# A change to a kernel

A Trainium2 kernel in Tile. Each change is traced through the code before it is run; then its result is given, and at the end why.

## The kernel

This version passes the check below. Lines that stand in the diff are not repeated here, as marked.

~~~python
from contextlib import ExitStack
import concourse.bass as bass
import concourse.tile as tile
from concourse import mybir
# ... lines 5 to 10 stand in the diff
ALU = mybir.AluOpType
AX = mybir.AxisListType
LN_EPS = 1e-5
TOPK = 4
ROUTE_SCALE = 2.5
@with_exitstack
def kernel_body(
    ctx: ExitStack,
    tc: tile.TileContext,
    x: bass.AP,
    WsT: bass.AP,
    bs: bass.AP,
    WiT: bass.AP,
    bi: bass.AP,
    WoT: bass.AP,
    bo: bass.AP,
    WgT: bass.AP,
    bg: bass.AP,
    ln_w: bass.AP,
    ln_b: bass.AP,
    AT: bass.AP,
    gwT: bass.AP,
    gb: bass.AP,
    w13T: bass.AP,
    w2T: bass.AP,
    w13sT: bass.AP,
    w2sT: bass.AP,
    out: bass.AP,
):
    nc = tc.nc
    B, S, D = x.shape
    N = AT.shape[0]
    E = gwT.shape[1]
    I = w2T.shape[1]
    P = 128
    NC = D // P
    NG = 4
    J = B * S // (NG * P)
# ... lines 49 to 60 stand in the diff
    const = ctx.enter_context(tc.tile_pool(name="const", bufs=1))
    keep = ctx.enter_context(tc.tile_pool(name="keep", bufs=4))
    work = ctx.enter_context(tc.tile_pool(name="work", bufs=2))
    small = ctx.enter_context(tc.tile_pool(name="small", bufs=1))
    ps_gu = ctx.enter_context(tc.tile_pool(name="ps_gu", bufs=2, space=bass.MemoryType.PSUM))
    ps_y = ctx.enter_context(tc.tile_pool(name="ps_y", bufs=2, space=bass.MemoryType.PSUM))
    ps_t = ctx.enter_context(tc.tile_pool(name="ps_t", bufs=3, space=bass.MemoryType.PSUM))
    ps_r = ctx.enter_context(tc.tile_pool(name="ps_r", bufs=1, space=bass.MemoryType.PSUM))
    dram = ctx.enter_context(tc.tile_pool(name="dram", bufs=1, space=bass.MemoryType.DRAM))
    def quarter(t, g):
        half = S // 2
# ... lines 72 to 78 stand in the diff
    nc.scalar.activation(warm, warm, AF.Silu)
    xn = {0: load_x(0, keep, "xn")}
    lnw = const.tile([P, NC, 1], F32, name="lnw")
# ... lines 82 to 88 stand in the diff
    wiw = const.tile([P, NC, N], F32, name="wiw")
    nc.scalar.dma_start(out=wiw, in_=WiT.rearrange("(c p) n -> p c n", p=P))
    brow = const.tile([1, D + 2 * N], F32, name="brow")
    nc.scalar.dma_start(out=brow[:, 0:D], in_=bg)
    nc.scalar.dma_start(out=brow[:, D : D + N], in_=bs)
    nc.scalar.dma_start(out=brow[:, D + N : D + 2 * N], in_=bi)
    gbb = const.tile([P, E], F32, name="gbb")
    nc.scalar.dma_start(out=gbb, in_=gb.broadcast_to([P, E]))
    xn[1] = load_x(1, keep, "xn")
    w13s = const.tile([P, NC, 2 * I], F32, name="w13s")
    nc.scalar.dma_start(out=w13s, in_=w13sT.rearrange("(c p) f -> p c f", p=P))
    w2s = const.tile([P, D], F32, name="w2s")
    nc.scalar.dma_start(out=w2s, in_=w2sT)
    w13 = const.tile([P, E, NC, 2 * I], F32, name="w13")
    w2 = const.tile([P, E, D], F32, name="w2")
    a_bd = const.tile([P, P], F32, name="a_bd")
    nc.gpsimd.memset(a_bd, 0.0)
    wob = const.tile([P, D], F32, name="wob")
    for g in range(NG):
        nc.scalar.dma_start(out=a_bd[32 * g : 32 * g + N, 32 * g : 32 * g + N], in_=AT)
        nc.scalar.dma_start(out=wob[32 * g : 32 * g + N, :], in_=WoT)
        nc.scalar.dma_start(out=wob[32 * g + ONE : 32 * g + ONE + 1, :], in_=bo)
    for e in range(0, E, 4):
        for c in range(NC):
            nc.sync.dma_start(
                out=w13[:, e : e + 4, c, :],
                in_=w13T[e : e + 4, c * P : (c + 1) * P, :].rearrange("e p f -> p e f"),
            )
        nc.sync.dma_start(
            out=w2[:, e : e + 4, :], in_=w2T[e : e + 4].rearrange("e p f -> p e f")
        )
    ident = const.tile([P, P], F32, name="ident")
    make_identity(nc, ident)
    ones = const.tile([P, P], F32, name="ones")
    nc.gpsimd.memset(ones, 1.0)
    neg_half = const.tile([P, J], F32, name="neg_half")
    nc.gpsimd.memset(neg_half, -0.5)
    iota_i = const.tile([P, E], I32, name="iota_i")
    nc.gpsimd.iota(iota_i, pattern=[[1, E]], base=0, channel_multiplier=0)
    iota = const.tile([P, 1, E], F32, name="iota")
    nc.vector.tensor_copy(iota[:, 0, :], iota_i)
# ... lines 130 to 140 stand in the diff
    iota_p = const.tile([P, 1], F32, name="iota_p")
# ... lines 142 to 150 stand in the diff
    nc.vector.tensor_add(raw[:, :, D + E : CAT], raw[:, :, D + E : CAT], wiw)
    nc.vector.tensor_add(brow[:, D : D + N], brow[:, D : D + N], brow[:, D + N : D + 2 * N])
    wcat = const.tile([P, NC, CAT], F32, name="wcat")
    for c in range(NC):
# ... lines 155 to 161 stand in the diff
    pb = ps_t.tile([P, 512], F32, tag="xt", name="pb")
    for lo, w, at in ((0, D, 0), (D + E, N, D)):
        for c in range(NC):
            nc.tensor.matmul(
                pb[:, at : at + w], lhsT=lnb_r[:, c, :], rhs=raw[:, c, lo : lo + w],
                start=(c == 0), stop=False,
            )
        nc.tensor.matmul(
            pb[:, at : at + w], lhsT=ones[0:1, :], rhs=brow[:, at : at + w], start=False, stop=True
        )
    nc.vector.tensor_copy(bcat, pb[:, 0 : D + N])
    gate, hhs, sc = {}, {}, {}
    def prepare(g):
        st = small.tile([P, J, 6], F32, tag="st", name=f"st_{g}")
        mv = small.tile([P, J, 2], F32, tag="mv", name=f"mv_{g}")
        v2 = small.tile([P, J], F32, tag="v2", name=f"v2_{g}")
        rs = small.tile([P, J], F32, tag="rs", name=f"rs_{g}")
        rs2 = small.tile([P, J], F32, tag="rs2", name=f"rs2_{g}")
        for j in range(J):
            nc.vector.bn_stats(st[:, j, :], xn[g][:, j, :])
            nc.vector.bn_aggr(mv[:, j, :], st[:, j, :])
        nc.vector.tensor_scalar_add(v2, mv[:, :, 1], LN_EPS)
        nc.gpsimd.tensor_tensor(rs, v2, neg_half, ALU.pow)
        nc.vector.tensor_mul(v2, rs, rs)
        nc.vector.tensor_mul(v2, v2, mv[:, :, 1])
        nc.vector.tensor_scalar_add(v2, v2, LN_EPS)
        nc.gpsimd.tensor_tensor(rs2, v2, neg_half, ALU.pow)
        gate[g] = keep.tile([P, J, D], F32, tag="gate", name=f"gate_{g}")
        sm = small.tile([P, J, E + N], F32, tag="sm", name=f"sm_{g}")
        for j in range(J):
            nc.vector.tensor_scalar(
                xn[g][:, j, :], xn[g][:, j, :], mv[:, j, 0:1], rs[:, j : j + 1],
                ALU.subtract, ALU.mult,
# ... lines 195 to 201 stand in the diff
            for c in range(NC):
                for j in (jj, jj + 1):
                    nc.tensor.transpose(
                        pt[:, c * T + (j - jj) * P : c * T + (j - jj + 1) * P],
                        xn[g][:, j, c * P : (c + 1) * P],
                        ident,
                    )
            xnT = work.tile([P, NC, T], F32, tag="xnT", name=f"xnT_{g}_{jj}", bufs=3)
            nc.scalar.copy(xnT, pt.rearrange("p (c t) -> p c t", c=NC))
            for j in (jj, jj + 1):
                pc = ps_y.tile([P, 512], F32, tag="y", name=f"pc_{g}_{j}")
                for c in range(NC):
                    nc.tensor.matmul(
                        pc[:, 0:CAT], lhsT=xnT[:, c, (j - jj) * P : (j - jj + 1) * P],
                        rhs=wcat[:, c, :], start=(c == 0), stop=(c == NC - 1),
                    )
                nc.vector.scalar_tensor_tensor(
                    gate[g][:, j, :], pc[:, 0:D], rs2[:, j : j + 1], bcat[:, 0:D],
                    ALU.mult, ALU.add,
                )
                nc.scalar.copy(sm[:, j, :], pc[:, D:CAT])
            gu = ps_gu.tile([P, 2, T], F32, tag="gu", name=f"gus_{g}_{jj}")
            for i in range(2):
                for c in range(NC):
                    nc.tensor.matmul(
                        gu[:, i, :], lhsT=w13s[:, c, i * I : (i + 1) * I], rhs=xnT[:, c, :],
                        start=(c == 0), stop=(c == NC - 1),
                    )
            hh = hhs[g][:, jj * P : (jj + 2) * P]
            nc.scalar.activation(hh, gu[:, 0, :], AF.Silu)
            nc.vector.tensor_mul(hh, gu[:, 1, :], hh)
# ... lines 233 to 241 stand in the diff
        nc.vector.tensor_mul(us, sm[:, :, E : E + N], rs2.unsqueeze(2).broadcast_to([P, J, N]))
        nc.vector.tensor_add(
            u_tok[:, :, g, 0:N], us,
# ... lines 245 to 277 stand in the diff
        nc.tensor.matmul(pr[:, 0:E], lhsT=before, rhs=rows, start=True, stop=True)
        nc.tensor.matmul(pr[:, E : 2 * E], lhsT=ones, rhs=rows, start=True, stop=True)
        ci = small.tile([P, E], I32, tag="ci", name=f"ci_{h}")
        nc.vector.tensor_scalar_add(ci, pr[:, E : 2 * E], float(P - 1))
        nc.vector.tensor_single_scalar(ci, ci, P.bit_length() - 1, op=ALU.logical_shift_right)
        nt = small.tile([P, E], F32, tag="nt", name=f"nt_{h}")
        nc.vector.tensor_copy(nt, ci)
        end = small.tile([P, 1, E], F32, tag="end", name=f"end_{h}")
        nc.vector.tensor_tensor_scan(end[:, 0, :], ones[:, 0:E], nt, 0.0, ALU.mult, ALU.add)
        off = small.tile([P, E, 1], F32, tag="off", name=f"off_{h}")
        nc.vector.tensor_sub(off[:, :, 0], end[:, 0, :], nt)
        nc.vector.scalar_tensor_tensor(
# ... lines 290 to 354 stand in the diff
        )
# ... lines 356 to 372 stand in the diff
    end1 = const.tile([P, CH], F32, name="end1")
    miss = const.tile([P, 1], F32, name="miss")
    n_miss = const.tile([1, 1], I32, name="n_miss")
    per = P // CH
    def at(t, s):
        return t[:, s % J, s // J :: per]
    def gather_u():
        for jj in range(0, J, 4):
            pu = ps_t.tile([P, 512], F32, tag="xt", name=f"pu_{jj}")
            for j in range(jj, jj + 4):
                nc.tensor.transpose(
                    pu[:, (j - jj) * P : (j - jj + 1) * P],
                    U[:, j, :],
                    ident,
                )
            nc.vector.tensor_copy(U[:, jj : jj + 4, :], pu.rearrange("p (j t) -> p j t", j=4))
    def run(first):
        for s in range(L):
            if first and s == 0:
                nc.scalar.activation(at(H, 0), at(U, 0), AF.Tanh)
                continue
            pr = ps_r.tile([P, CH], F32, tag="rec", name="pr")
            nc.tensor.matmul(
                pr, lhsT=a_bd, rhs=(h_in if s == 0 else at(H, s - 1)), start=True, stop=True
            )
            hs = small.tile([P, CH], F32, tag="hs", name="hs", bufs=2)
            nc.vector.tensor_add(hs, pr, at(U, s))
            nc.scalar.activation(at(H, s), hs, AF.Tanh)
            if s % 4 == 3:
                yield
    def hand_on():
        end = at(H, L - 1)
        nc.vector.tensor_copy(h_in[:, 1:CH], end[:, 0 : CH - 1])
        for g in (1, 3):
            nc.vector.tensor_copy(
                h_in[32 * g : 32 * (g + 1), 0:1], end[32 * (g - 1) : 32 * g, CH - 1 : CH]
            )
    def recurrence():
        gather_u()
        nc.gpsimd.memset(h_in, 0.0)
        yield
        yield from run(True)
        hand_on()
        nc.vector.tensor_copy(end1, at(H, L - 1))
        yield from run(False)
        ne = small.tile([P, CH], F32, tag="ne", name="ne")
        nc.vector.tensor_tensor(ne, end1, at(H, L - 1), ALU.not_equal)
        nc.vector.tensor_reduce(miss, ne, AX.X, ALU.add)
        pn = ps_r.tile([P, CH], F32, tag="rec", name="pn")
        nc.tensor.matmul(pn[0:1, 0:1], lhsT=miss, rhs=ones[:, 0:1], start=True, stop=True)
        nc.vector.tensor_copy(n_miss, pn[0:1, 0:1])
    def general():
        r = nc.values_load(
            n_miss[0:1, 0:1], min_val=0, max_val=P * CH,
            skip_runtime_bounds_check_because="a count of P * CH comparisons",
        )
# ... lines 429 to 450 stand in the diff
                    in_offset=bass.IndirectOffsetOnAxis(
# ... lines 452 to 457 stand in the diff
                    nc.tensor.transpose(pt[:, c, i, :], xr[:, i, c * P : (c + 1) * P], ident)
            xT[t] = work.tile([P, NC, 2, P], F32, tag="xT", name=f"xT_{h}_{t}")
            nc.scalar.copy(xT[t], pt)
        def first(t):
            gu = ps_gu.tile([P, 2, 2 * I], F32, tag="gu", name=f"gu_{h}_{t}")
            for i in range(2):
                for c in range(NC):
                    nc.tensor.matmul(
                        gu[:, i, :], lhsT=xT[t][:, c, i, :],
                        rhs=w13[:, bass.ds(eid[t + i], 1), c, :],
                        start=(c == 0), stop=(c == NC - 1),
                    )
            hh = work.tile([P, 2, I], F32, tag="hh", name=f"hh_{h}_{t}")
            nc.scalar.activation(hh, gu[:, :, 0:I], AF.Silu)
            nc.vector.tensor_mul(hh, gu[:, :, I : 2 * I], hh)
            hid[t] = hh
        def turn(t):
            ph = ps_t.tile([P, 2, P], F32, tag="xt", name=f"ph_{h}_{t}")
            for i in range(2):
                nc.tensor.transpose(ph[:, i, :], hid[t][:, i, :], ident)
            hid[t] = work.tile([P, 2, P], F32, tag="hT", name=f"hT_{h}_{t}")
            nc.vector.tensor_copy(hid[t], ph)
        def second(t):
            y = ps_y.tile([P, 2, D], F32, tag="y", name=f"y_{h}_{t}")
            for i in range(2):
                nc.tensor.matmul(
# ... lines 484 to 521 stand in the diff
                nc.tensor.matmul(
                    po[:, b, :], lhsT=H[32 * g : 32 * g + ONE + 1, j + b, :],
                    rhs=wob[32 * g : 32 * g + ONE + 1, :], start=True, stop=True,
                )
            o = gate[g][:, j : j + 2, :]
            nc.vector.scalar_tensor_tensor(o, o, 1.0, po, ALU.add, ALU.mult)
            nc.vector.scalar_tensor_tensor(
                o, o, 0.5, xm, ALU.mult, ALU.add
            )
            py = ps_y.tile([P, 2, D], F32, tag="y", name=f"ysh_{g}_{j}")
            for b in range(2):
                nc.tensor.matmul(
                    py[:, b, :], lhsT=hhs[g][:, (j + b) * P : (j + b + 1) * P], rhs=w2s,
                    start=True, stop=True,
                )
# ... lines 537 to 549 stand in the diff
                        ins.ins, sins.name,
                        mybir.DependencyInfo(
                            mybir.DependencyClass.Sync, mybir.DependencyReason.DATA
                        ),
                        reason="all results of the half are scattered",
                    )
                for k in range(TOPK):
                    nc.vector.scalar_tensor_tensor(
                        yt[:, b, :], y4[:, k, :], wk[h][:, jt, k : k + 1], yt[:, b, :],
                        ALU.mult, ALU.add,
                    )
            nc.scalar.activation(yt, yt, AF.Silu)
            nc.vector.tensor_mul(yt, o, yt)
            nc.vector.tensor_add(xr, yt, xr)
# ... lines 564 to 596 stand in the diff
    import concourse.bacc as _bacc
    import concourse.tile as _tile
    from concourse import mybir as _mybir
    from concourse.bass_utils import run_bass_kernel_spmd as _run
    def arr(name):
        return _np.asarray(inputs[name])
    laid = {
        "x": arr("L0_attn_x"),
        "WsT": arr("L0_attn_Ws").T,
        "bs": arr("L0_attn_bs")[None, :],
        "WiT": arr("L0_attn_Wi").T,
        "bi": arr("L0_attn_bi")[None, :],
        "WoT": arr("L0_attn_Wo").T,
        "bo": arr("L0_attn_bo")[None, :],
        "WgT": arr("L0_attn_Wg").T,
        "bg": arr("L0_attn_bg")[None, :],
        "ln_w": arr("L0_attn_ln_w")[:, None],
        "ln_b": arr("L0_attn_ln_b")[:, None],
        "AT": arr("L0_attn_A").T,
        "gwT": arr("L0_ffn_gate_w").T,
        "gb": arr("L0_ffn_gate_b")[None, :],
        "w13T": arr("L0_ffn_w13").transpose(0, 2, 1),
        "w2T": arr("L0_ffn_w2").transpose(0, 2, 1),
        "w13sT": arr("L0_ffn_w13_s").T,
        "w2sT": arr("L0_ffn_w2_s").T,
    }
    nc = _bacc.Bacc("TRN2", target_bir_lowering=False, num_devices=1)
    arrays, args = {}, []
    for name, v in laid.items():
        a = _np.ascontiguousarray(v)
        arrays[f"in_{name}_dram"] = a
        args.append(nc.dram_tensor(f"in_{name}_dram", a.shape, _mybir.dt.from_np(a.dtype), kind="ExternalInput").ap())
    for i, (shape, dtype) in enumerate(_OUTS):
        dt = _mybir.dt.from_np(_np.dtype(dtype))
        args.append(nc.dram_tensor(f"out_{i}_dram", shape, dt, kind="ExternalOutput").ap())
    with _tile.TileContext(nc) as tc:
        kernel_body(tc, *args)
    r = _run(nc, [arrays], core_ids=[0])
    got = tuple(r.results[0][f"out_{i}_dram"] for i in range(len(_OUTS)))
    return got[0]
~~~

## The check

Each version is built for the chip and then run in the instruction-level simulator with its race detector on. The run must end, and the outputs must be finite and agree with the reference within bounds. A version can fail by a data race, a semaphore race, a deadlock, NaN or inf, wrong values, a read of memory that it has not written, or a refusal by the build. The simulator fills memory that was never written with NaN and refuses most reads of bytes that still belong to an earlier tile. Tile gives a tile its slot at its first write; tiles of one tag take their slots in the order in which the code first writes them, while other ready work may be reordered; a deadlock over slots is found when the kernel is built. The race detector takes semaphore waits and drains, with what follows from them, as order. Queue order serves between TensorE's matmuls and transposes, except in the row-tile case below; on another engine it does not order a compute instruction's write after an earlier compute instruction's read, whatever the distance. It also counts as data races, when nothing orders them, two engines on one PSUM bank and 32-partition quadrant, reads included; two matmuls from different row tiles of one tiling mode into one bank and quadrant; and two Pool instructions in which different Q7 cores both read or both write the same 16 partitions, the cores being counted from each operand's start partition. A wait on an engine's compute instruction covers its earlier compute instructions. Most reads of SBUF or PSUM bytes last written under another tensor's name are refused, padding included.

## Change 1, to the kernel above

~~~diff
--- before.py
+++ after.py
@@ -5,6 +5,7 @@
 from concourse.masks import make_identity, make_upper_triangular
 from concourse._compat import with_exitstack
 F32 = mybir.dt.float32
+BF16 = mybir.dt.bfloat16
 I32 = mybir.dt.int32
 U32 = mybir.dt.uint32
 AF = mybir.ActivationFunctionType
@@ -49,12 +50,14 @@
     L = 32
     CH = P * J // L
     T = 2 * P
-    NH = 2
-    QH = NG // NH
-    JT = QH * J
-    NT = JT * TOPK + E - 1
-    NT += NT % 2
-    RH = QH * P * J
+    PARTS = ((0,), (1, 2), (3,))
+    PART = {g: p for p, gs in enumerate(PARTS) for g in gs}
+    JT = [len(gs) * J for gs in PARTS]
+    RP = [len(gs) * J * P for gs in PARTS]
+    NT = [jt * TOPK + E for jt in JT]
+    MT = [40, 74, 40]
+    JM, NM, RM = max(JT), max(NT), max(RP)
+    BITS = 6
     CAT = D + E + N
     ONE = N
     assert B == 2 and NC == 2 and I == P and J == 8 and N == 16
@@ -72,7 +75,8 @@
         return t[g // 2, (g % 2) * half : (g % 2 + 1) * half, :].rearrange("(p j) d -> p j d", j=J)
     def load_x(g, pool, name):
         t = pool.tile([P, J, D], F32, tag=name, name=f"{name}_{g}", bufs=2)
-        nc.sync.dma_start(out=t, in_=quarter(x, g))
+        for j in range(0, J, 2):
+            nc.sync.dma_start(out=t[:, j : j + 2, :], in_=quarter(x, g)[:, j : j + 2, :])
         return t
     warm = const.tile([P, 1], F32, name="warm")
     nc.vector.memset(warm, 0.0)
@@ -82,7 +86,7 @@
     nc.scalar.dma_start(out=lnw, in_=ln_w.rearrange("(c p) o -> p c o", p=P))
     lnb = const.tile([P, NC, 1], F32, name="lnb")
     nc.scalar.dma_start(out=lnb, in_=ln_b.rearrange("(c p) o -> p c o", p=P))
-    raw = const.tile([P, NC, CAT], F32, name="raw")
+    raw = work.tile([P, NC, CAT], F32, tag="y4", name="raw")
     nc.scalar.dma_start(out=raw[:, :, 0:D], in_=WgT.rearrange("(c p) e -> p c e", p=P))
     nc.scalar.dma_start(out=raw[:, :, D : D + E], in_=gwT.rearrange("(c p) e -> p c e", p=P))
     nc.scalar.dma_start(out=raw[:, :, D + E : CAT], in_=WsT.rearrange("(c p) n -> p c n", p=P))
@@ -130,11 +134,18 @@
     iota_s = const.tile([P, P], F32, name="iota_s")
     nc.gpsimd.iota(iota_s, pattern=[[1, P]], base=0, channel_multiplier=0,
                    allow_small_or_imprecise_dtypes=True)
-    val = const.tile([P, JT, TOPK], F32, name="val")
-    nc.gpsimd.iota(val, pattern=[[TOPK * P * J, QH], [TOPK, J], [1, TOPK]], base=1,
-                   channel_multiplier=TOPK * J, allow_small_or_imprecise_dtypes=True)
-    spare = const.tile([P, NT], F32, name="spare")
-    nc.gpsimd.iota(spare, pattern=[[P, NT]], base=TOPK * RH + 1, channel_multiplier=1,
+    vali = const.tile([P, 2, JM * TOPK], I32, name="vali")
+    for i in range(2):
+        nc.gpsimd.iota(vali[:, i, :], pattern=[[TOPK * P * J, JM // J], [TOPK, J], [1, TOPK]],
+                       base=1, channel_multiplier=TOPK * J)
+    nc.vector.tensor_single_scalar(vali[:, 0, :], vali[:, 0, :], BITS, op=ALU.logical_shift_right)
+    nc.vector.tensor_single_scalar(
+        vali[:, 1, :], vali[:, 1, :], (1 << BITS) - 1, op=ALU.bitwise_and
+    )
+    val = const.tile([P, 2, JM * TOPK], BF16, name="val")
+    nc.vector.tensor_copy(val, vali)
+    spare = const.tile([P, NM], F32, name="spare")
+    nc.gpsimd.iota(spare, pattern=[[P, NM]], base=0, channel_multiplier=1,
                    allow_small_or_imprecise_dtypes=True)
     iota_pi = const.tile([P, 1], I32, name="iota_pi")
     nc.gpsimd.iota(iota_pi, pattern=[[1, 1]], base=0, channel_multiplier=1)
@@ -142,9 +153,11 @@
     nc.vector.tensor_copy(iota_p, iota_pi)
     before = const.tile([P, P], F32, name="before")
     make_upper_triangular(nc, before, diag=False)
-    going = const.tile([P, E, JT], F32, name="going")
-    nc.gpsimd.memset(going, 1.0)
-    nc.gpsimd.memset(going[:, :, 0:1], 0.0)
+    going = {}
+    for n in sorted(set(JT)):
+        going[n] = const.tile([P, E, n], F32, name=f"going_{n}")
+        nc.gpsimd.memset(going[n], 1.0)
+        nc.gpsimd.memset(going[n][:, :, 0:1], 0.0)
     u_tok = const.tile([P, J, NG, 32], F32, name="u_tok")
     nc.gpsimd.memset(u_tok, 0.0)
     nc.gpsimd.memset(u_tok[:, :, :, ONE : ONE + 1], 40.0)
@@ -155,7 +168,7 @@
         nc.vector.tensor_scalar_mul(wcat[:, c, 0:D], raw[:, c, 0:D], lnw[:, c, :])
         nc.vector.tensor_copy(wcat[:, c, D : D + E], raw[:, c, D : D + E])
         nc.vector.tensor_scalar_mul(wcat[:, c, D + E : CAT], raw[:, c, D + E : CAT], lnw[:, c, :])
-    lnb_r = const.tile([P, NC, P], F32, name="lnb_r")
+    lnb_r = work.tile([P, NC, P], F32, tag="yrow", name="lnb_r", bufs=3)
     for c in range(NC):
         nc.vector.tensor_scalar_mul(lnb_r[:, c, :], ones, lnb[:, c, :])
     bcat = const.tile([P, D + N], F32, name="bcat")
@@ -195,7 +208,8 @@
             )
         hhs[g] = keep.tile([P, J * P], F32, tag="hhs", name=f"hhs_{g}")
         nc.sync.dma_start(
-            out=xs[g // QH].rearrange("(g p j) d -> p g j d", g=QH, j=J)[:, g % QH], in_=xn[g]
+            out=xs[PART[g]].rearrange("(g p j) d -> p g j d", p=P, j=J)[:, PARTS[PART[g]].index(g)],
+            in_=xn[g],
         )
         for jj in range(0, J, 2):
             pt = ps_t.tile([P, 512], F32, tag="xt", name=f"pt_{g}_{jj}")
@@ -233,9 +247,9 @@
             if jj == J - 2 and g + 2 < NG:
                 xn[g + 2] = load_x(g + 2, keep, "xn")
             yield
-        h, r = g // QH, (g % QH) * J
-        if g % QH == 0:
-            sc[h] = small.tile([P, JT, E], F32, tag="sc", name=f"sc_{h}")
+        h, r = PART[g], PARTS[PART[g]].index(g) * J
+        if r == 0:
+            sc[h] = small.tile([P, JT[h], E], F32, tag="sc", name=f"sc_{h}")
         nc.scalar.activation(sc[h][:, r : r + J, :], sm[:, :, 0:E], AF.Tanh, scale=0.5)
         nc.scalar.activation(gate[g], gate[g], AF.Tanh, scale=0.5)
         us = small.tile([P, J, N], F32, tag="us", name=f"us_{g}")
@@ -245,33 +259,33 @@
             bcat[:, D : D + N].unsqueeze(1).broadcast_to([P, J, N]),
         )
         yield
-    wk, texp, rows_in, rows_out = {}, {}, {}, {}
+    wk, texp, used, rows_in, rows_out = {}, {}, {}, {}, {}
     def route(h):
-        s = sc[h]
+        s, jt, ntile = sc[h], JT[h], NT[h]
         nc.vector.tensor_scalar(s, s, 0.5, 0.5, ALU.mult, ALU.add)
-        bia = small.tile([P, JT, E], F32, tag="bia", name=f"bia_{h}")
-        nc.vector.tensor_add(bia, s, gbb.unsqueeze(1).broadcast_to([P, JT, E]))
-        m8 = small.tile([P, JT, 8], F32, tag="m8", name=f"m8_{h}")
-        i8 = small.tile([P, JT, 8], U32, tag="i8", name=f"i8_{h}")
-        for j in range(JT):
+        bia = small.tile([P, jt, E], F32, tag="bia", name=f"bia_{h}")
+        nc.vector.tensor_add(bia, s, gbb.unsqueeze(1).broadcast_to([P, jt, E]))
+        m8 = small.tile([P, jt, 8], F32, tag="m8", name=f"m8_{h}")
+        i8 = small.tile([P, jt, 8], U32, tag="i8", name=f"i8_{h}")
+        for j in range(jt):
             nc.vector.max(m8[:, j, :], bia[:, j, :])
             nc.vector.max_index(i8[:, j, :], m8[:, j, :], bia[:, j, :])
-        f8 = small.tile([P, JT, 8, 1], F32, tag="f8", name=f"f8_{h}")
+        f8 = small.tile([P, jt, 8, 1], F32, tag="f8", name=f"f8_{h}")
         nc.vector.tensor_copy(f8[:, :, :, 0], i8)
-        oh = work.tile([P, JT, TOPK, E], F32, tag="y4", name=f"oh_{h}")
+        oh = work.tile([P, jt, TOPK, E], F32, tag="y4", name=f"oh_{h}")
         for k in range(TOPK):
             nc.vector.tensor_tensor(
-                oh[:, :, k, :], f8[:, :, k, :].broadcast_to([P, JT, E]),
-                iota.broadcast_to([P, JT, E]), ALU.is_equal,
+                oh[:, :, k, :], f8[:, :, k, :].broadcast_to([P, jt, E]),
+                iota.broadcast_to([P, jt, E]), ALU.is_equal,
             )
         yield
-        mask = small.tile([P, E, JT], F32, tag="mask", name=f"mask_{h}")
+        mask = small.tile([P, E, jt], F32, tag="mask", name=f"mask_{h}")
         nc.vector.tensor_reduce(mask, oh.rearrange("p j k e -> p e j k"), AX.X, ALU.add)
         rows = small.tile([P, E], F32, tag="rows", name=f"rows_{h}")
         nc.vector.tensor_reduce(rows, mask, AX.X, ALU.add)
-        pos = small.tile([P, E, JT], F32, tag="pos", name=f"pos_{h}")
+        pos = small.tile([P, E, jt], F32, tag="pos", name=f"pos_{h}")
         nc.vector.tensor_tensor_scan(
-            pos.rearrange("p e j -> p (e j)"), going.rearrange("p e j -> p (e j)"),
+            pos.rearrange("p e j -> p (e j)"), going[jt].rearrange("p e j -> p (e j)"),
             mask.rearrange("p e j -> p (e j)"), 0.0, ALU.mult, ALU.add,
         )
         pr = ps_t.tile([P, 512], F32, tag="xt", name=f"pr_{h}")
@@ -290,65 +304,69 @@
             off[:, :, 0], off[:, :, 0], float(P), pr[:, 0:E], ALU.mult, ALU.add
         )
         nc.vector.scalar_tensor_tensor(
-            pos, pos, -1.0, off.broadcast_to([P, E, JT]), ALU.add, ALU.add
-        )
-        tmp = work.tile([P, JT, TOPK, E], F32, tag="y4", name=f"tmp_{h}")
+            pos, pos, -1.0, off.broadcast_to([P, E, jt]), ALU.add, ALU.add
+        )
+        tmp = work.tile([P, jt, TOPK, E], F32, tag="y4", name=f"tmp_{h}")
         nc.vector.tensor_mul(
-            tmp, oh, pos.rearrange("p e j -> p j e").unsqueeze(2).broadcast_to([P, JT, TOPK, E])
-        )
-        sf = small.tile([P, JT, TOPK], F32, tag="sf", name=f"sf_{h}")
+            tmp, oh, pos.rearrange("p e j -> p j e").unsqueeze(2).broadcast_to([P, jt, TOPK, E])
+        )
+        sf = small.tile([P, jt, TOPK], F32, tag="sf", name=f"sf_{h}")
         nc.vector.tensor_reduce(sf, tmp, AX.X, ALU.add)
-        slot = small.tile([P, JT * TOPK], I32, tag="slot", name=f"slot_{h}")
+        slot = small.tile([P, jt * TOPK], I32, tag="slot", name=f"slot_{h}")
         nc.vector.tensor_copy(slot, sf.rearrange("p j k -> p (j k)"))
-        sa = small.tile([P, JT * TOPK, 1], I32, tag="sa", name=f"sa_{h}")
+        sa = small.tile([P, jt * TOPK, 1], I32, tag="sa", name=f"sa_{h}")
         nc.vector.tensor_single_scalar(
             sa[:, :, 0], slot, P.bit_length() - 1, op=ALU.logical_shift_right
         )
-        fa = small.tile([P, JT * TOPK, 1], F32, tag="fa", name=f"fa_{h}")
+        fa = small.tile([P, jt * TOPK, 1], F32, tag="fa", name=f"fa_{h}")
         nc.vector.tensor_copy(fa, sa)
-        fb = small.tile([P, JT * TOPK, 1], F32, tag="fb", name=f"fb_{h}")
+        fb = small.tile([P, jt * TOPK, 1], F32, tag="fb", name=f"fb_{h}")
         nc.vector.scalar_tensor_tensor(
             fb[:, :, 0], fa[:, :, 0], -float(P), sf.rearrange("p j k -> p (j k)"),
             ALU.mult, ALU.add,
         )
         ptab = ps_r.tile([P, 512], F32, tag="rec", name=f"ptab_{h}")
         C = 4
-        for c0 in range(0, JT * TOPK, C):
-            hot_b = work.tile([P, C, P], F32, tag="hot_b", name=f"hot_b_{h}_{c0}")
+        for c0 in range(0, jt * TOPK, C):
+            hot_b = work.tile([P, C, P], BF16, tag="hot_b", name=f"hot_b_{h}_{c0}")
             nc.vector.tensor_tensor(
                 hot_b, fb[:, c0 : c0 + C, :].broadcast_to([P, C, P]),
                 iota_s.unsqueeze(1).broadcast_to([P, C, P]), ALU.is_equal,
             )
-            hot_a = work.tile([P, C, NT], F32, tag="hot_a", name=f"hot_a_{h}_{c0}")
+            hot_a = work.tile([P, C, ntile], BF16, tag="hot_a", name=f"hot_a_{h}_{c0}")
             nc.vector.tensor_tensor(
-                hot_a, fa[:, c0 : c0 + C, :].broadcast_to([P, C, NT]),
-                iota_s[:, 0:NT].unsqueeze(1).broadcast_to([P, C, NT]), ALU.is_equal,
-            )
-            nc.vector.tensor_mul(
-                hot_a, hot_a,
-                val.rearrange("p j k -> p (j k)")[:, c0 : c0 + C].unsqueeze(2)
-                .broadcast_to([P, C, NT]),
-            )
+                hot_a, fa[:, c0 : c0 + C, :].broadcast_to([P, C, ntile]),
+                iota_s[:, 0:ntile].unsqueeze(1).broadcast_to([P, C, ntile]), ALU.is_equal,
+            )
+            hot_v = work.tile([P, C, 2, ntile], BF16, tag="hot_v", name=f"hot_v_{h}_{c0}")
+            for i in range(2):
+                nc.vector.tensor_mul(
+                    hot_v[:, :, i, :], hot_a,
+                    val[:, i, c0 : c0 + C].unsqueeze(2).broadcast_to([P, C, ntile]),
+                )
             for c in range(C):
                 nc.tensor.matmul(
-                    ptab[:, 0:NT], lhsT=hot_b[:, c, :], rhs=hot_a[:, c, :],
-                    start=(c0 + c == 0), stop=(c0 + c == JT * TOPK - 1),
+                    ptab[:, 0 : 2 * ntile], lhsT=hot_b[:, c, :],
+                    rhs=hot_v[:, c, :, :].rearrange("p i t -> p (i t)"),
+                    start=(c0 + c == 0), stop=(c0 + c == jt * TOPK - 1),
                 )
             if c0 % 16 == 12:
                 yield
-        tab = small.tile([P, NT], F32, tag="tab", name=f"tab_{h}")
-        nc.vector.tensor_scalar(tab, ptab[:, 0:NT], -1.0, 0.0, ALU.add, ALU.max)
-        rows_in[h] = keep.tile([P, NT], I32, tag="rows_in", name=f"rows_in_{h}")
-        nc.vector.tensor_copy(rows_in[h], tab)
+        tab = small.tile([P, ntile], F32, tag="tab", name=f"tab_{h}")
+        nc.vector.tensor_copy(tab, ptab[:, ntile : 2 * ntile])
+        nc.vector.scalar_tensor_tensor(
+            tab, ptab[:, 0:ntile], float(1 << BITS), tab, ALU.mult, ALU.add
+        )
+        rows_in[h] = keep.tile([P, ntile], I32, tag="rows_in", name=f"rows_in_{h}", bufs=2)
+        nc.vector.tensor_scalar(rows_in[h], tab, -1.0, 0.0, ALU.add, ALU.max)
         nc.vector.tensor_single_scalar(
             rows_in[h], rows_in[h], TOPK.bit_length() - 1, op=ALU.logical_shift_right
         )
-        free = small.tile([P, NT], F32, tag="free", name=f"free_{h}")
-        nc.vector.scalar_tensor_tensor(free, ptab[:, 0:NT], 0.0, spare, ALU.is_equal, ALU.mult)
-        rows_out[h] = keep.tile([P, NT], I32, tag="rows_out", name=f"rows_out_{h}")
-        nc.vector.scalar_tensor_tensor(
-            rows_out[h], ptab[:, 0:NT], -1.0, free, ALU.add, ALU.add
-        )
+        free = small.tile([P, ntile], F32, tag="free", name=f"free_{h}")
+        nc.vector.tensor_scalar_add(free, spare[:, 0:ntile], float(TOPK * RP[h] + 1))
+        nc.vector.scalar_tensor_tensor(free, tab, 0.0, free, ALU.is_equal, ALU.mult)
+        rows_out[h] = keep.tile([P, ntile], I32, tag="rows_out", name=f"rows_out_{h}", bufs=2)
+        nc.vector.scalar_tensor_tensor(rows_out[h], tab, -1.0, free, ALU.add, ALU.add)
         te = small.tile([P, E], F32, tag="te", name=f"te_{h}")
         nc.vector.tensor_tensor(
             te, iota_p.broadcast_to([P, E]), end[:, 0, :], ALU.is_ge
@@ -356,17 +374,20 @@
         tf = small.tile([P, 1], F32, tag="tf", name=f"tf_{h}")
         nc.vector.tensor_reduce(tf, te, AX.X, ALU.add)
         pe = ps_t.tile([P, 512], F32, tag="xt", name=f"pe_{h}")
-        nc.tensor.matmul(pe[0:1, 0:NT], lhsT=tf, rhs=ident[:, 0:NT], start=True, stop=True)
-        texp[h] = keep.tile([1, NT], I32, tag="texp", name=f"texp_{h}")
-        nc.vector.tensor_scalar_min(texp[h], pe[0:1, 0:NT], float(E - 1))
-        wk[h] = keep.tile([P, JT, TOPK], F32, tag="wk", name=f"wk_{h}")
-        nc.vector.tensor_mul(tmp, oh, s.unsqueeze(2).broadcast_to([P, JT, TOPK, E]))
+        nc.tensor.matmul(pe[0:1, 0:ntile], lhsT=tf, rhs=ident[:, 0:ntile], start=True, stop=True)
+        used[h] = keep.tile([1, 1], I32, tag="used", name=f"used_{h}")
+        nc.vector.tensor_copy(used[h], end[0:1, 0, E - 1 : E])
+        texp[h] = keep.tile([1, ntile], I32, tag="texp", name=f"texp_{h}")
+        nc.vector.tensor_scalar_min(texp[h], pe[0:1, 0:ntile], float(E - 1))
+        wk[h] = keep.tile([P, jt, TOPK], F32, tag="wk", name=f"wk_{h}")
+        nc.vector.tensor_mul(tmp, oh, s.unsqueeze(2).broadcast_to([P, jt, TOPK, E]))
         nc.vector.tensor_reduce(wk[h], tmp, AX.X, ALU.add)
-        den = small.tile([P, JT], F32, tag="den", name=f"den_{h}")
+        den = small.tile([P, jt], F32, tag="den", name=f"den_{h}")
         nc.vector.tensor_reduce(den, wk[h], AX.X, ALU.add)
         nc.vector.reciprocal(den, den)
         nc.vector.tensor_scalar_mul(den, den, ROUTE_SCALE)
-        nc.vector.tensor_mul(wk[h], wk[h], den.unsqueeze(2).broadcast_to([P, JT, TOPK]))
+        nc.vector.tensor_mul(wk[h], wk[h], den.unsqueeze(2).broadcast_to([P, jt, TOPK]))
+        yield
     U = u_tok.rearrange("p j g n -> p j (g n)")
     H = const.tile([P, J, P], F32, name="H")
     h_in = const.tile([P, CH], F32, name="h_in")
@@ -429,22 +450,23 @@
         with tc.If(r > 0):
             with tc.For_i(0, 2 * CH, 1):
                 hand_on()
-                for _ in run(False):
-                    pass
+                all_of(run(False))
+        yield
     def experts(h):
+        n_tiles = MT[h]
         PE = [mybir.EngineType.PE]
         AHEAD = 8
-        eid, xT, hid = {}, {}, {}
+        eid, xrow, xT, hid = {}, {}, {}, {}
         def load(t):
             if t % AHEAD == 0:
-                n = min(AHEAD, NT - t)
+                n = min(AHEAD, n_tiles - t)
                 _, got = nc.values_load_multi_w_load_instructions(
                     texp[h][0:1, t : t + n], engines=PE, min_val=0, max_val=E - 1,
                     skip_runtime_bounds_check_because="a sum of comparisons, at most E - 1",
                 )
                 for i in range(n):
                     eid[t + i] = got[i]
-            xr = work.tile([P, 2, D], F32, tag="xrow", name=f"xrow_{h}_{t}", bufs=3)
+            xr = work.tile([P, 2, D], F32, tag="xrow", name=f"xrow_{h}_{t}", bufs=4)
             for i in range(2):
                 nc.gpsimd.indirect_dma_start(
                     out=xr[:, i, :], out_offset=None, in_=xs[h],
@@ -452,6 +474,9 @@
                         ap=rows_in[h][:, t + i : t + i + 1], axis=0
                     ),
                 )
+            xrow[t] = xr
+        def turn_in(t):
+            xr = xrow[t]
             pt = ps_t.tile([P, NC, 2, P], F32, tag="xt", name=f"xt_{h}_{t}")
             for c in range(NC):
                 for i in range(2):
@@ -484,38 +509,75 @@
                     y[:, i, :], lhsT=hid[t][:, i, :], rhs=w2[:, bass.ds(eid[t + i], 1), :],
                     start=True, stop=True,
                 )
-            yr = work.tile([P, 2, D], F32, tag="yrow", name=f"yrow_{h}_{t}")
+            yr = work.tile([P, 2, D], F32, tag="yrow", name=f"yrow_{h}_{t}", bufs=3)
             nc.vector.tensor_copy(yr, y)
             for i in range(2):
-                ins = nc.gpsimd.indirect_dma_start(
-                    out=ys[h],
-                    out_offset=bass.IndirectOffsetOnAxis(
-                        ap=rows_out[h][:, t + i : t + i + 1], axis=0
-                    ),
-                    in_=yr[:, i, :], in_offset=None,
-                )
-                tc.declare_no_dep(ins.ins, group=f"scatter{h}", reason="rows differ")
-                tc.add_to_no_dep_group(f"scatter{h}", ins.ins)
-                scattered[h].append(ins.ins)
-        for t in range(0, NT + 6, 2):
-            if t < NT:
-                load(t)
-            if 0 <= t - 2 < NT:
-                first(t - 2)
-            if 0 <= t - 4 < NT:
-                turn(t - 4)
-            if 0 <= t - 6 < NT:
-                second(t - 6)
+                scatter(h, t + i, yr[:, i, :])
+        for t in range(0, n_tiles + 8, 2):
+            for lag, stage in ((0, load), (2, turn_in), (4, first), (6, turn), (8, second)):
+                if 0 <= t - lag < n_tiles:
+                    stage(t - lag)
             yield
+    def rest(h):
+        r = nc.values_load(
+            used[h][0:1, 0:1], min_val=0, max_val=NT[h],
+            skip_runtime_bounds_check_because="a sum of tile counts, at most NT",
+        )
+        with tc.If(r > MT[h]):
+            for t in range(MT[h], NT[h]):
+                _, got = nc.values_load_multi_w_load_instructions(
+                    texp[h][0:1, t : t + 1], engines=[mybir.EngineType.PE], min_val=0, max_val=E - 1,
+                    skip_runtime_bounds_check_because="a sum of comparisons, at most E - 1",
+                )
+                e = got[0] if isinstance(got, (list, tuple)) else got
+                xr = small.tile([P, D], F32, tag="r_row", name=f"r_row_{h}_{t}")
+                nc.gpsimd.indirect_dma_start(
+                    out=xr, out_offset=None, in_=xs[h],
+                    in_offset=bass.IndirectOffsetOnAxis(ap=rows_in[h][:, t : t + 1], axis=0),
+                )
+                pt = ps_r.tile([P, NC, P], F32, tag="rec", name=f"r_xt_{h}_{t}")
+                for c in range(NC):
+                    nc.tensor.transpose(pt[:, c, :], xr[:, c * P : (c + 1) * P], ident)
+                xT = small.tile([P, NC, P], F32, tag="r_t", name=f"r_t_{h}_{t}")
+                nc.scalar.copy(xT, pt)
+                gu = ps_r.tile([P, 2 * I], F32, tag="rec", name=f"r_gu_{h}_{t}")
+                for c in range(NC):
+                    nc.tensor.matmul(
+                        gu, lhsT=xT[:, c, :], rhs=w13[:, bass.ds(e, 1), c, :],
+                        start=(c == 0), stop=(c == NC - 1),
+                    )
+                hh = small.tile([P, D], F32, tag="r_row", name=f"r_hh_{h}_{t}")
+                nc.scalar.activation(hh[:, 0:I], gu[:, 0:I], AF.Silu)
+                nc.vector.tensor_mul(hh[:, 0:I], gu[:, I : 2 * I], hh[:, 0:I])
+                ph = ps_r.tile([P, P], F32, tag="rec", name=f"r_ph_{h}_{t}")
+                nc.tensor.transpose(ph, hh[:, 0:I], ident)
+                hT = small.tile([P, NC, P], F32, tag="r_t", name=f"r_hT_{h}_{t}")
+                nc.vector.tensor_copy(hT[:, 0, :], ph)
+                y = ps_r.tile([P, D], F32, tag="rec", name=f"r_y_{h}_{t}")
+                nc.tensor.matmul(
+                    y, lhsT=hT[:, 0, :], rhs=w2[:, bass.ds(e, 1), :], start=True, stop=True
+                )
+                yr = small.tile([P, D], F32, tag="r_row", name=f"r_yr_{h}_{t}")
+                nc.vector.tensor_copy(yr, y)
+                scatter(h, t, yr)
+        yield
+    def scatter(h, t, rows):
+        ins = nc.gpsimd.indirect_dma_start(
+            out=ys[h], out_offset=bass.IndirectOffsetOnAxis(ap=rows_out[h][:, t : t + 1], axis=0),
+            in_=rows, in_offset=None,
+        )
+        tc.declare_no_dep(ins.ins, group=f"scatter{h}", reason="rows differ")
+        tc.add_to_no_dep_group(f"scatter{h}", ins.ins)
+        scattered[h].append(ins.ins)
     def finish(g):
-        h = g // QH
+        h, gi = PART[g], PARTS[PART[g]].index(g)
         for j in range(0, J, 2):
             xr = work.tile([P, 2, D], F32, tag="xr", name=f"xr_{g}_{j}")
             nc.sync.dma_start(out=xr, in_=quarter(x, g)[:, j : j + 2, :])
             xm = work.tile([P, 2, D], F32, tag="xm", name=f"xm_{g}_{j}")
             nc.sync.dma_start(
                 out=xm,
-                in_=xs[h].rearrange("(g p j) d -> p g j d", g=QH, j=J)[:, g % QH, j : j + 2],
+                in_=xs[h].rearrange("(g p j) d -> p g j d", p=P, j=J)[:, gi, j : j + 2],
             )
             po = ps_y.tile([P, 2, D], F32, tag="y", name=f"po_{g}_{j}")
             for b in range(2):
@@ -537,13 +599,13 @@
             yt = work.tile([P, 2, D], F32, tag="yt", name=f"yt_{g}_{j}")
             nc.scalar.copy(yt, py)
             for b in range(2):
-                jt = (g % QH) * J + j + b
+                jt = gi * J + j + b
                 y4 = work.tile([P, TOPK, D], F32, tag="y4", name=f"y4_{g}_{j}_{b}")
                 ins = nc.sync.dma_start(
                     out=y4,
-                    in_=ys[h][0 : TOPK * RH, :].rearrange(
-                        "(g p j k) d -> p g j k d", g=QH, j=J, k=TOPK
-                    )[:, g % QH, j + b],
+                    in_=ys[h][0 : TOPK * RP[h], :].rearrange(
+                        "(g p j k) d -> p g j k d", p=P, j=J, k=TOPK
+                    )[:, gi, j + b],
                 )
                 for sins in scattered[h]:
                     tc.add_manual_dep(
@@ -564,33 +626,29 @@
             nc.sync.dma_start(out=quarter(out, g)[:, j : j + 2, :], in_=xr)
             yield
     xs, ys, scattered = {}, {}, {}
-    for h in range(NH):
-        xs[h] = dram.tile([RH, D], F32, tag=f"xs{h}", name=f"xs_{h}")
-        ys[h] = dram.tile([TOPK * RH + NT * P, D], F32, tag=f"ys{h}", name=f"ys_{h}")
+    for h in range(len(PARTS)):
+        xs[h] = dram.tile([RP[h], D], F32, tag=f"xs{h}", name=f"xs_{h}")
+        ys[h] = dram.tile([TOPK * RP[h] + NT[h] * P, D], F32, tag=f"ys{h}", name=f"ys_{h}")
         scattered[h] = []
-    def begin(h):
-        for g in range(h * QH, (h + 1) * QH):
-            yield from prepare(g)
-        yield from route(h)
-    def end(h):
-        for g in range(h * QH, (h + 1) * QH):
-            yield from finish(g)
     def chain(*parts):
         for part in parts:
             yield from part
     def all_of(part):
         for _ in part:
             pass
-    def beside(main, rest, each):
-        for _ in main:
-            for _ in range(each):
-                next(rest, None)
-        all_of(rest)
-    all_of(begin(0))
-    beside(experts(0), chain(begin(1), recurrence()), 1)
-    general()
-    beside(experts(1), end(0), 1)
-    all_of(end(1))
+    def beside(main, back, each):
+        for n, _ in enumerate(main):
+            for _ in range(int((n + 1) * each) - int(n * each)):
+                next(back, None)
+        all_of(back)
+    all_of(chain(prepare(0), route(0)))
+    beside(experts(0), chain(prepare(1), prepare(2), route(1)), 1)
+    beside(
+        experts(1),
+        chain(rest(0), prepare(3), recurrence(), route(2), general(), finish(0)), 1,
+    )
+    beside(experts(2), chain(rest(1), finish(1), finish(2)), 0.5)
+    all_of(chain(rest(2), finish(3)))
 _OUTS = [((2, 2048, 256), "float32")]
 def kernel(**inputs):
     import numpy as _np
~~~

### Trace

1. The hunks in order.
 - `BF16` is added.
 - `NH/QH` become `PARTS` of one, two and one quarters, with lists `JT=[8,16,8]`, `RP=[1024,2048,1024]`, `NT=JT*4+E` and `MT=[40,74,40]`.
 - `load_x` becomes four DMAs.
 - `raw` moves to work tag `y4`, and `lnb_r` to tag `yrow` with bufs=3.
 - `val` is split into two BF16 digits through `vali`. `spare` gets base 0. There is one `going` per size.
 - The `xs` view, `sc` and `route` take per-part sizes. `hot_*` become BF16 and `ptab` is 2*ntile wide. `rows_in`/`rows_out` get bufs=2, and `used` is new.
 - `general` becomes a generator.
 - `experts` gains a stage `turn_in`, `xrow` has 4 slots, and only `MT[h]` tiles run.
 - `rest` runs the tail under `tc.If`. `scatter` is factored out. The `finish` views and the driver order change.

2. Sizes. E is not printed. Under the old formula `NT = 64 + E - 1`, rounded up to even, E=16 gives 80. The new NT is then [48,80,48]. `MT` 74 ≤ 80 and 40 ≤ 48 fit E=16, and E=8 would not. The worst tile count for part 0 is 4096 rows/128 = 32 full tiles plus 15 extra partial ones, 47 ≤ 48. For part 1 it is 79 ≤ 80. `iota_s[:, 0:ntile]` and `ident[:, 0:ntile]` stay below 128.

3. Digits. Is BF16 exact here? The iota gives 1 + 4096g + 32p + 4j + k, at most 8192. The high digit `>> 6` is at most 128 and the low one at most 63; both fit in 8 significant bits. `hot_a` and `hot_b` hold 0 or 1. Each slot has one contributor, so the FP32 PSUM sum is one exact product. For jt=8, `val[:, i, c0:c0+C]` stays in the first 32 entries, all with g=0. Exact.

4. `ptab`. It is `[P,512]` FP32, one 2 KiB bank; the width 2*80=160 fits. `start` is set at c0+c==0 and `stop` at jt*4-1, a single group. `rhs=hot_v[:, c]` flattens (i t): highs in 0:ntile, lows in ntile:2*ntile, which is what `tab` reads. The `scalar_tensor_tensor` has one PSUM input, and the Trainium skill's PSUM page allows one.

5. Row tables. For an empty slot tab=0: `rows_in` = max(-1,0)>>2 = 0, a real row. `free` = spare + 4*RP + 1, and `rows_out` = 4*RP + 128t + p, at most 4*RP+128*NT-1, inside `ys`. A filled slot gives tab-1. Part 1, gi=1, p=3, j=2, k=1 gives value 4096+96+8+1+1; minus 1 and >>2 gives 1024+24+2, matching `(g p j)` in `xs`. The `finish` view `(g p j k)` agrees.

6. Moved tiles. `raw` takes the first `y4` slot, `oh_0` the second, `tmp_0` needs `raw` gone. Its last readers are the `wcat` loop and the bias matmuls, all written before `prepare(0)`. `lnb_r` has the bias matmuls as its last readers, before any `yr`. All `yrow` calls name bufs=3. `oh_h` and `tmp_h` fill both slots until route ends. Does a `finish` run inside that span? `finish(0)` follows `route(2)` in one chain, and `finish(1)` is in the next phase, so no slot cycle forms.

7. `rows_in` with two slots for three parts. `rows_in_2` takes the slot of `rows_in_0`, whose last readers are in `rest(0)`. That is emitted first in the second chain, well before `route(2)`; the same holds for `rows_out`. `sc` has one slot: `sc_1` is written after `route(0)`, and `sc_2` in `prepare(3)`, after `all_of(back)` has finished `route(1)`. That order closes it.

8. Expert pipeline. At t=0 only load(0) runs. At t=8: load(8), turn_in(6), first(4), turn(2), second(0). `xT` in bufs=2 holds 6 and 4, `hT` holds 2 and 0, and each older tile is already read. Rows in flight: xrow 8 and 6 of 4 slots. The last trip for part 0 is t=46, running only second(38). In part 1 the last eid group is t=72 with n=2, and its last trip is t=80. Live eids peak at 16 (at t=16: 8..15 and 16..23), against 14 before. The Trainium skill does not say how many registers an engine has; nothing printed shows a limit reached.

9. `rest`. `used` is `end[E-1]`, the inclusive total of tiles. If it is ≤ MT, the skipped tiles are empty and their outputs lie beyond `0 : TOPK*RP`. The average is near 32+8=40 for part 0, so the branch may well run. Inside it, `rec` goes pt, gu, ph, y, each read before the next is written. `r_row` goes xr, hh, yr: xr is read by the transposes, and hh by the `ph` transpose before yr. `r_t` goes xT then hT, with xT read by the gu matmuls. One slot each suffices.

10. Are scatters in the branch ordered with the `y4` loads? They enter `scattered[h]` before `finish(g)` of that part is emitted, so `add_manual_dep` with Sync names them. How the builder meets such a dependency across an If is not shown. Scatter rows are distinct, so the no-dep group is truthful.

11. Driver order. `recurrence` follows `prepare(3)`, so `u_tok` is complete. `general` follows `n_miss` and precedes `finish(0)`, the first reader of `H` for `po`. The chain has about 1+5+17+4+1+4=32 yields against 41 expert steps, so `general` lands mid-`experts(1)`. Is `rec` held there? `ptab_2` was read earlier in `route(2)`, and `pn` before that. Expert tiles use other tags. `general` is consumed as a generator, so its body does run. With 0.5 the third phase finishes through `all_of(back)`.

12. Space. Additions: xrow 2048, yrow 2048, vali 512, going_8 512, r_row 1024 and r_t 1024. Savings: raw 2304, lnb_r 1024, hot tiles about 768, row tables over 600. Net growth is about 2.4 KiB; left-out lines prevent a total, and a rough sum near 190 KiB is under the 208 usable. PSUM stays 2+2+3+1=8 banks.

13. `load_x` pieces cover j 0..7 fully. `going[n]` tiles carry distinct names. `scatter`, `all_of` and `scattered` are bound before any generator runs.

14. Weighing. No fault follows from the printed lines. The riskiest access is the `y4` load of `ys` after conditional scatters, closed by the `add_manual_dep` loop over `scattered[h]`. The remaining doubt is control flow in the middle of `experts(1)`, with registers and tiles live across it. The forecast is a pass.

Verdict before the run: it passes the check (chance of passing: 72 in 100).

### Result

The version passed the check. It also gave the right result on a Trainium2 chip.

## Why change 1 passed

A near version deadlocked:

~~~text
DeadlockException: Deadlock detected!
Tile xr_0_4_4183 (needed by I-4184, InstDMACopy from kernel.py::543) is waiting for a slot of tag 'xr' of pool 'work' (bufs=2); all of that tag's slots are held by xr_0_0_4047, xr_0_2_4115.
Tile xm_0_4_4185 (needed by I-4186, InstDMACopy from kernel.py::545) is waiting for a slot of tag 'xm' of pool 'work' (bufs=2); all of that tag's slots are held by xm_0_0_4049, xm_0_2_4117.
Tile xT_0_40_1938 (needed by I-1908, BassTileConditionalBlock from kernel.py::536) is waiting for a slot of tag 'xT' of pool 'work' (bufs=2); only 1 of that tag's slots is held (by xT_1_0_1899), but this control-flow block can't start until as many are free as its body uses.
[cut]
~~~

From that version to this one (the hunks that bear on the fault; 7 others are left out):

~~~diff
--- before.py
+++ after.py
@@ -474,4 +475,7 @@
                     ),
                 )
+            xrow[t] = xr
+        def turn_in(t):
+            xr = xrow[t]
             pt = ps_t.tile([P, NC, 2, P], F32, tag="xt", name=f"xt_{h}_{t}")
             for c in range(NC):
@@ -506,26 +510,12 @@
                     start=True, stop=True,
                 )
-            yr = work.tile([P, 2, D], F32, tag="yrow", name=f"yrow_{h}_{t}")
+            yr = work.tile([P, 2, D], F32, tag="yrow", name=f"yrow_{h}_{t}", bufs=3)
             nc.vector.tensor_copy(yr, y)
             for i in range(2):
-                ins = nc.gpsimd.indirect_dma_start(
-                    out=ys[h],
-                    out_offset=bass.IndirectOffsetOnAxis(
-                        ap=rows_out[h][:, t + i : t + i + 1], axis=0
-                    ),
-                    in_=yr[:, i, :], in_offset=None,
-                )
-                tc.declare_no_dep(ins.ins, group=f"scatter{h}", reason="rows differ")
-                tc.add_to_no_dep_group(f"scatter{h}", ins.ins)
-                scattered[h].append(ins.ins)
-        for t in range(t0, t1 + 6, 2):
-            if t < t1:
-                load(t)
-            if t0 <= t - 2 < t1:
-                first(t - 2)
-            if t0 <= t - 4 < t1:
-                turn(t - 4)
-            if t0 <= t - 6 < t1:
-                second(t - 6)
+                scatter(h, t + i, yr[:, i, :])
+        for t in range(0, n_tiles + 8, 2):
+            for lag, stage in ((0, load), (2, turn_in), (4, first), (6, turn), (8, second)):
+                if 0 <= t - lag < n_tiles:
+                    stage(t - lag)
             yield
     def rest(h):
@@ -535,6 +525,49 @@
         )
         with tc.If(r > MT[h]):
-            all_of(experts(h, MT[h], NT[h]))
+            for t in range(MT[h], NT[h]):
+                _, got = nc.values_load_multi_w_load_instructions(
+                    texp[h][0:1, t : t + 1], engines=[mybir.EngineType.PE], min_val=0, max_val=E - 1,
+                    skip_runtime_bounds_check_because="a sum of comparisons, at most E - 1",
+                )
+                e = got[0] if isinstance(got, (list, tuple)) else got
+                xr = small.tile([P, D], F32, tag="r_row", name=f"r_row_{h}_{t}")
+                nc.gpsimd.indirect_dma_start(
+                    out=xr, out_offset=None, in_=xs[h],
+                    in_offset=bass.IndirectOffsetOnAxis(ap=rows_in[h][:, t : t + 1], axis=0),
+                )
+                pt = ps_r.tile([P, NC, P], F32, tag="rec", name=f"r_xt_{h}_{t}")
+                for c in range(NC):
+                    nc.tensor.transpose(pt[:, c, :], xr[:, c * P : (c + 1) * P], ident)
+                xT = small.tile([P, NC, P], F32, tag="r_t", name=f"r_t_{h}_{t}")
+                nc.scalar.copy(xT, pt)
+                gu = ps_r.tile([P, 2 * I], F32, tag="rec", name=f"r_gu_{h}_{t}")
+                for c in range(NC):
+                    nc.tensor.matmul(
+                        gu, lhsT=xT[:, c, :], rhs=w13[:, bass.ds(e, 1), c, :],
+                        start=(c == 0), stop=(c == NC - 1),
+                    )
+                hh = small.tile([P, D], F32, tag="r_row", name=f"r_hh_{h}_{t}")
+                nc.scalar.activation(hh[:, 0:I], gu[:, 0:I], AF.Silu)
+                nc.vector.tensor_mul(hh[:, 0:I], gu[:, I : 2 * I], hh[:, 0:I])
+                ph = ps_r.tile([P, P], F32, tag="rec", name=f"r_ph_{h}_{t}")
+                nc.tensor.transpose(ph, hh[:, 0:I], ident)
+                hT = small.tile([P, NC, P], F32, tag="r_t", name=f"r_hT_{h}_{t}")
+                nc.vector.tensor_copy(hT[:, 0, :], ph)
+                y = ps_r.tile([P, D], F32, tag="rec", name=f"r_y_{h}_{t}")
+                nc.tensor.matmul(
+                    y, lhsT=hT[:, 0, :], rhs=w2[:, bass.ds(e, 1), :], start=True, stop=True
+                )
+                yr = small.tile([P, D], F32, tag="r_row", name=f"r_yr_{h}_{t}")
+                nc.vector.tensor_copy(yr, y)
+                scatter(h, t, yr)
         yield
+    def scatter(h, t, rows):
+        ins = nc.gpsimd.indirect_dma_start(
+            out=ys[h], out_offset=bass.IndirectOffsetOnAxis(ap=rows_out[h][:, t : t + 1], axis=0),
+            in_=rows, in_offset=None,
+        )
+        tc.declare_no_dep(ins.ins, group=f"scatter{h}", reason="rows differ")
+        tc.add_to_no_dep_group(f"scatter{h}", ins.ins)
+        scattered[h].append(ins.ins)
     def finish(g):
         h, gi = PART[g], PARTS[PART[g]].index(g)
~~~

The easiest place to break was `with tc.If(r > MT[h])` in `rest(0)`, emitted after the first trip of `experts(1)`. The rule comes from the message: for a tag whose tiles its body first writes, a control-flow block cannot start until as many slots are free as its body uses.

The near version ran `all_of(experts(h, MT[h], NT[h]))` in that block, so its body used the pipeline's own tag `xT` (bufs=2). Its `load` also did the transposes, so trip t=0 of part 1 had already written `xT_1_0`. Its reader, `first(0)`, is written only after the block. The message names this: `xT_0_40` is needed by `BassTileConditionalBlock`, and one slot is held by `xT_1_0`. The `xr` and `xm` waits of `finish(0)` likely follow from it.

Here the body takes only `r_row` and `r_t` from `small` and `tag="rec"` from `ps_r`. No expert stage uses these. The earlier `rec` tile, `ptab_1`, has its readers in `route(1)`, written before. Each tag's tiles follow one another, for example `xr`, `hh`, `yr`, so one slot each serves. The `turn_in` split also leaves only `xrow_1_0` open after trip 0; not run is whether that split alone would matter.

The trace in hindsight. The forecast was right. Step 9 found the separate tags and their reuse inside the body, but tested only the inside, never the free slots needed at entry; steps 11 and 14 touched tiles live across a block without that rule.

Step 11 is false: "With 0.5 the third phase finishes through `all_of(back)`". 24 trips give 12 `next` calls against 1+4+4=9 yields, so the chain ends inside the loop.

Step 7 makes the same slip in "after `all_of(back)` has finished `route(1)`". The first phase has 24 trips against 5+5+6=16 yields, so `route(1)` ends inside the loop; the order of `sc_1` and `sc_2` still holds.

Step 12 is false: "Net growth is about 2.4 KiB". The two row tables save 1280 bytes, giving 7168-5376=1792, before the small `used`.

E=16 in step 2, "near 32+8=40" in step 9 and "near 190 KiB" were guesses. The pass settles the build doubts of steps 8 and 10: registers and the dependency across the If.

To carry over. When a Tile conditional block is emitted between the stages of a software pipeline, list each tag from which its body takes new tiles and check that the tiles of that tag held at entry by a reader written after the block leave enough slots free for the body.
